# A change to a kernel

A Trainium2 kernel in raw Bass. Each change is traced through the code before it is run; then its result is given, and at the end why.

## The inputs

The reference program's inputs, by name, type and shape:

~~~text
x: float32 [3327, 128]
adj: float32 [3327, 3327]
L0_gnn_W: float32 [128, 128]
L0_gnn_b: float32 [128]
L1_gnn_cmt_weight: float32 [4096, 1]
L1_gnn_W: float32 [128, 128]
L1_gnn_a1: float32 [128, 1]
L1_gnn_a2: float32 [128, 1]
L2_gnn_node_weight: float32 [256, 128]
L2_gnn_node_bias: float32 [128]
L2_gnn_edge_weight: float32 [128, 128]
L2_gnn_edge_bias: float32 [128]
L3_gnn_gat_W: float32 [3, 128, 128]
L3_gnn_gat_a: float32 [3, 256, 1]
L3_gnn_edge_Wih: float32 [384, 128]
L3_gnn_edge_Whh: float32 [384, 128]
L3_gnn_edge_bih: float32 [384]
L3_gnn_edge_bhh: float32 [384]
L3_gnn_node_Wih: float32 [384, 128]
L3_gnn_node_Whh: float32 [384, 128]
L3_gnn_node_bih: float32 [384]
L3_gnn_node_bhh: float32 [384]
~~~

## The kernel

This version passes the check below. Parts that the changes do not touch are left out, as marked.

~~~python
from contextlib import ExitStack
import concourse.bass as bass
from concourse import mybir
from concourse.alu_op_type import AluOpType as ALU
ACT = mybir.ActivationFunctionType
AX = mybir.AxisListType
F32, BF16, F16, F8, I8, I32 = (mybir.dt.float32, mybir.dt.bfloat16, mybir.dt.float16, mybir.dt.float8e4,
                               mybir.dt.int8, mybir.dt.int32)
N, F = 3327, 128
P = 128
TILES = -(-N // P)
NP = TILES * P
GROUPS = TILES // 2
GW = 2 * P
CHUNKS = GROUPS
CW = 2 * GW
HEADS = 3
ALPHA = 0.2
EPS = 1e-5
FAR = -1e30
MAX_WIDTH = 512
BLOCKS = [(o, min(MAX_WIDTH, NP - o)) for o in range(0, NP, MAX_WIDTH)]
NB = len(BLOCKS)
BT = MAX_WIDTH // P
G3 = 3 * F
VR = 6 * HEADS
WIN = 128.0
WINDOWS = 14
HW_ = HEADS * WINDOWS
ROUND64 = 1.5 * 2.0 ** 23
SPAN = 40.0
def program(nc, d, out):
    ctx = ExitStack()
    with ctx:
        def sb(name, shape, dt=F32):
            return ctx.enter_context(nc.sbuf_tensor(name, shape, dt))
        def sem(name):
            return ctx.enter_context(nc.semaphore(name))
# ... lines 39 to 42 left out
        es_flat = es[:].rearrange("p t f -> p (t f)")
        shared = sb("shared", [P, NP])
        ring = sb("ring", [P, CHUNKS, CW])
        ring_flat = ring[:].rearrange("p c w -> p (c w)")
        arena = sb("arena", [P, TILES * NP // 4])
        def piece(space, at, width):
            return space[:, at:at + width]
        pos8 = arena[:].bitcast(F8).rearrange("p (t n) -> p t n", t=TILES)
        E = [piece(arena, k * NP, NP) for k in range(3)]
        rows = [piece(ring_flat, 0, NP), piece(ring_flat, NP, NP), piece(arena, 3 * NP, NP)]
        half_ = lambda space, k: space[:, k * NP // 2:(k + 1) * NP // 2].bitcast(BF16)
        tops = [half_(es_flat, 0), half_(arena, 8), half_(arena, 9)]
        below = [half_(arena, 10 + k) for k in range(3)]
        UT = shared
        nat = [shared[:], es_flat, xT[:], y[:].rearrange("p t f -> p (t f)")]
        EL = [piece(ring_flat, 0, NP), piece(ring_flat, NP, NP), es_flat, shared[:]]
        rp = xT
        mbc_general = [piece(arena, k * NP, NP) for k in (3, 4)]
        turned_general = piece(arena, 5 * NP, NP)
        x16 = shared[:].bitcast(F16).rearrange("p (t k f) -> p t k f", t=TILES, k=2)
        V = shared[:]
        wh = piece(shared, 0, TILES * P // 2).bitcast(BF16).rearrange("p (t c) -> p t c", t=TILES)
        WH_END = TILES * P // 2
        oh = piece(shared, WH_END, TILES * HW_ // 2).bitcast(BF16).rearrange("p (q c) -> p q c", c=WINDOWS)
        WS = WH_END + TILES * HW_ // 2
        T3, tw, dl, a0 = (piece(shared, WS + k * BT * HW_, BT * HW_) for k in range(4))
        ub = sb("ub", [P, 2, MAX_WIDTH])
        upb = piece(es_flat, 0, 2 * MAX_WIDTH).rearrange("p (a n) -> p a n", a=2)
        unb = piece(es_flat, 16 * F, 2 * MAX_WIDTH).rearrange("p (a n) -> p a n", a=2)
        bench = sb("bench", [P, 4 * GW])
        stage = piece(bench, 0, 2 * GW).rearrange("p (a n) -> p a n", a=2)
        scaled = piece(bench, 0, 4 * P).rearrange("p (a n) -> p a n", a=4)
        hb4 = piece(bench, 0, BT * F).rearrange("p (a f) -> p a f", a=BT)
        nm16 = piece(bench, 2 * GW, 2 * GW).bitcast(F16).rearrange("p (a n) -> p a n", a=2)[:, :, 0:MAX_WIDTH]
        Q78 = TILES * HEADS
        raw, e_, dd, idx, ctr, tt_, r1, r2, v_ = (piece(bench, k * Q78, Q78) for k in range(9))
        gscr = piece(bench, 0, 6 * TILES).rearrange("p (t r) -> p t r", r=6)
        hb = sb("hb", [P, 2, F])
        ident = sb("ident", [P, P])
# ... lines 82 to 122 left out
        MN = sb("MN", [P, TILES, HEADS])
# ... lines 124 to 127 left out
        ps = ctx.enter_context(nc.psum_tensor("ps", [P, 8, MAX_WIDTH], F32))
        ps_flat = ps[:].rearrange("p b n -> p (b n)")
        def UA(par):
            return ps[:, par, 0:GW]
        def U0(g):
            return ps_flat[:, bass.ds(g * GW, GW)]
        def Z0(par):
            return ps[:, (7, 0)[par], 0:GW].rearrange("p (a f) -> p a f", a=2)
        def GT(par):
            return ps[:, 4 + 2 * par:6 + 2 * par, :]
        V_kept = nc.dram_tensor("V_kept", [P, NP], F32, kind="Internal").ap()
# ... lines 139 to 214 left out
        u3_out = sem("u3_out")
        g3_done = sem("g3_done")
        g_out = sem("g_out")
        sw_done = sem("sw_done")
        sw_out = sem("sw_out")
        sw_turned = sem("sw_turned")
        win_step = sem("win_step")
        win_done = sem("win_done")
        mb_done = sem("mb_done")
        mb_out = sem("mb_out")
        row_in = [sem(f"row_in{s}") for s in range(3)]
# ... lines 226 to 246 left out
            def __init__(self, space):
                cells = space[:, 4 * F:16 * F].rearrange("p (k a f) -> p k a f", k=6, a=2)
                self.pre = space[:, 0:4 * F].rearrange("p (a f) -> p a f", a=2)
                self.hn, self.inn, self.rh, self.cand, self.n, self.hm = (cells[:, k] for k in range(6))
        one_space = Cells(es_flat)
        two_spaces = [Cells(ring_flat[:, 16 * F * par:16 * F * (par + 1)]) for par in range(2)]
        CONSTS = 6 + 2 * WINDOWS
        W_ALL = 16 * 19
        R2 = NB * TILES
        R3 = R2 + NB * TILES
        RELU_TILES = list(range(2, TILES, 3))
        MIN_TILES = [t for t in range(TILES) if t not in RELU_TILES]
        def Z1(k):
            return ps[:, (7, 0, 1, 2, 3, 4, 5)[k % NB], :].rearrange("p (a n) -> p a n", a=2)
        POINTS = [13 + 2 * b for b in range(NB)]
        def groups(eng, body):
            body(0, 0, 0)
            body(1, 1, 0)
            with eng.Fori(0, (GROUPS - 3) // 2) as i:
                body(i * 2 + 2, 0, i + 1)
                body(i * 2 + 3, 1, i + 1)
            body(GROUPS - 1, 0, GROUPS // 2)
        def is_(g, k):
            return isinstance(g, int) and g == k
        def either(eng, section, which):
            eng.wait_ge(flag_ready, which + 1)
            general = eng.value_load(flag[0:1, which:which + 1], min_val=0, max_val=1)
            with eng.If(general):
                section(True)
            with eng.Else():
                section(False)
        GL = 18
        def passed(eng, s):
            eng.sem_inc(s, 1)
        def ge(eng, s, value):
            if not isinstance(value, int) or value > 0:
                eng.wait_ge(s, value)
        def tiles_of(b):
            return range(b * BT, min((b + 1) * BT, TILES))
        def ring_count(base, b, t):
            return base // CHUNKS + b * (TILES // CHUNKS) + t // CHUNKS + 1
        def chunks():
            for b, (o_, w) in enumerate(BLOCKS):
                for t in range(TILES):
                    yield b * TILES + t, b, t, o_, w
        @block.sync
        def _(sp):
# ... lines 294 to 305 left out
            def nat_load(t):
                if t == 3:
                    sp.wait_ge(wprod, 1)
                if t >= 4:
                    sp.wait_ge(nat_used, t - 3)
                sp.dma_start(nat[t % 4], d["adj"][t // 2, :, t % 2]).then_inc(nat_in[t % 4], 16)
# ... lines 312 to 322 left out
            def layer2(general):
                if general:
                    for t in range(TILES):
                        sp.wait_ge(gl_ve, GL * t)
                        if t:
                            sp.wait_ge(gl_pe, 9 * t)
                        else:
                            sp.wait_ge(gl_bc, NB)
                        sp.dma_start(EL[0], d["adj"][t // 2, :, t % 2]).then_inc(gl_in, 16)
                    sp.wait_ge(gl_ve, GL * TILES)
                else:
                    sp.wait_ge(used1, TILES)
            either(sp, layer2, 1)
            def ring_load(base, n, b, t, w):
                sp.wait_ge(ring_free, base + n + 1)
                sp.dma_start(ring[:, t % CHUNKS, 0:w], d["adjB"][b, t, :, 0:w]).then_inc(ring_in[t % CHUNKS], 16)
            for n, b, t, o_, w in chunks():
                ring_load(R2, n, b, t, w)
            def kept(negative):
                if negative:
                    for n, b, t, o_, w in chunks():
                        ge(sp, nblock_used, n - 1)
                        sp.dma_start(unb[:, n % 2, 0:w], d["adjB"][b, t, :, 0:w]).then_inc(nblock_in[n % 2], 16)
                sp.wait_ge(v_out, NB)
                sp.dma_start(V_kept, V).then_inc(v_kept, 16)
            for n, b, t, o_, w in chunks():
                if b == 2 and t == CHUNKS:
                    either(sp, kept, 0)
                ring_load(R3, n, b, t, w)
            def heads(general):
                if general:
                    sp.wait_ge(win_done, NB)
                    sp.dma_start(V, V_kept).then_inc(v_back, 16)
                    for k in range(HEADS):
                        with sp.Fori(0, GROUPS) as g:
                            for tt in range(2):
                                i = k * TILES + g * 2 + tt
                                sp.wait_ge(fb_ve, i * 18 + 1)
                                passed(sp, sync_passed)
                                sp.dma_start(E[0], d["adj"][bass.ds(g, 1), :, tt].rearrange("o p n -> (o p) n")
                                             ).then_inc(fb_in, 16)
                    return
                for n in range(HEADS * TILES):
                    if n == 2:
                        sp.wait_ge(sw_done, NB)
                    ge(sp, q_ready, n - 2)
                    sp.dma_start(rows[n % 3], d["adjR"][n % TILES]).then_inc(row_in[n % 3], 16)
            sp.wait_ge(ring_free, CHUNKS + R3 + NB * TILES)
            either(sp, heads, 2)
            full = N // P
            half = full // 2
# ... lines 374 to 380 left out
        def _(pool):
# ... lines 382 to 395 left out
            g_.affine_select(out=selE4[:], in_=selE4[:], compare_op=ALU.is_ge, fill=0.0, base=2,
                             pattern=[[32, 4], [3, 2 * HEADS]], channel_multiplier=-1)
            g_.tensor_scalar(nid[:], ident[:], -1.0, 1.0, ALU.mult, ALU.add).then_inc(consts, 1)
            pool.wait_ge(fade_done, 1)
            for t in range(TILES):
# ... lines 401 to 408 left out
            def negative_pattern(negative):
                if negative:
                    for n, b, t, o_, w in chunks():
                        if t // BT == b:
                            pool.wait_ge(nblock_in[n % 2], (n // 2 + 1) * 16)
                            cut = unb[:, n % 2, (t % BT) * P:(t % BT + 1) * P]
                            g_.tensor_tensor(cut, cut, nid[:], ALU.mult).then_inc(nblock_cut, 1)
            def ring_cuts(blocks):
                for b in blocks:
                    for t in tiles_of(b):
                        pool.wait_ge(ring_in[t % CHUNKS], ring_count(R3, b, t) * 16)
                        cut = ring[:, t % CHUNKS, (t % BT) * P:(t % BT + 1) * P]
                        g_.tensor_tensor(cut, cut, nid[:], ALU.mult).then_inc(cut_ring, 1)
# ... lines 422 to 424 left out
            def heads(general):
                if general:
                    return
                for n in range(HEADS * TILES):
                    t = n % TILES
                    pool.wait_ge(row_in[n % 3], (n // 3 + 1) * 16)
                    cut = rows[n % 3][:, t * P:(t + 1) * P]
                    g_.tensor_tensor(cut, cut, nid[:], ALU.mult).then_inc(row_cut, 1)
            either(pool, heads, 2)
        @block.scalar
        def _(act):
            A_ = nc.scalar.activation
            def copy_u(seq, g, par, scale=1.0, src=None):
                act.wait_ge(u_done, seq * GROUPS + g + 1)
                act.wait_ge(z_done, seq * GROUPS + g + (2 if is_(g, 0) else 1))
                return A_(ub[:, par, 0:GW], UA(par) if src is None else src, ACT.Copy, scale=scale)
            def roots(layer):
                act.wait_ge(mv_done, layer + 1)
                A_(std[:, :], var[:, :], ACT.Sqrt, bias=epsc[:], scale=1 / F).then_inc(root, 1)
            def turn_copies(first, banks, sums=None):
                for b, (o_, w) in enumerate(BLOCKS):
                    bank = banks[b % len(banks)]
                    act.wait_ge(turned, first + b + 1)
                    if sums is None:
                        A_(xT[:, o_:o_ + w], ps[:, bank, 0:w], ACT.Copy).then_inc(xT_done, 1)
                        continue
                    real = min(w, N - o_)
                    op = A_(xT[:, o_:o_ + real], ps[:, bank, 0:real], ACT.Copy, accum_out=sums[:, b:b + 1])
                    if real < w:
                        op = A_(xT[:, o_ + real:o_ + w], ps[:, bank, real:w], ACT.Copy)
                    op.then_inc(xT_done, 1)
            for t in range(TILES):
                act.wait_ge(nat_in[t % 4], (t // 4 + 1) * 16)
                if t == 0:
                    act.wait_ge(consts, 1)
                A_(nat[t % 4], nat[t % 4], ACT.Copy, accum_out=rs[:, t:t + 1]).then_inc(summed, 1)
                act.wait_ge(summed, t + 1)
                A_(sd[:, t:t + 1], rs[:, t:t + 1], ACT.Sqrt, bias=ones[:, 0:1]).then_inc(sd_done, 1)
            groups(act, lambda g, par, n: copy_u(0, g, par, src=U0(g)).then_inc(u_out, 1))
            roots(0)
            turn_copies(0, range(4), xs7)
# ... lines 466 to 470 left out
            def layer2(general):
                if general:
                    for b, (o_, w) in enumerate(BLOCKS):
                        act.wait_ge(gl_mm, b + 1)
                        A_(shared[:, o_:o_ + w], ps[:, b, 0:w], ACT.Copy).then_inc(gl_bc, 1)
                    for t in range(TILES):
                        act.wait_ge(gl_ve, GL * t + 7)
                        A_(EL[0], EL[0], ACT.Exp, bias=zf[:, 1:2], accum_out=zf[:, 0:1]).then_inc(gl_ac, 1)
                        act.wait_ge(gl_pe, 9 * t + 8)
                        A_(ub[:, 0, 0:P], ps[:, 7, 0:P], ACT.Copy).then_inc(gl_ac, 1)
                    return
                for t in range(TILES):
# ... lines 483 to 492 left out
                def relu_pair(k):
                    act.wait_ge(rz_done, k + 1)
                    ge(act, y_done, GROUPS + k - 1)
                    for tt in range(2):
                        op = A_(hb4[:, 2 * (k % 2) + tt], Z1(k)[:, tt, 0:F], ACT.Relu, scale=rz[:, 2 * k + tt:2 * k + tt + 1])
                    op.then_inc(z_out, 1)
# ... lines 499 to 510 left out
            for b, (o_, w) in enumerate(BLOCKS):
# ... lines 512 to 514 left out
                A_(ub[:, par, 0:w], ps[:, par, 0:w], ACT.Copy)
                A_(upb[:, par, 0:w], ps[:, 2 + par, 0:w], ACT.Copy).then_inc(u2_out, 1)
            roots(2)
            def u3_copy(b):
                o_, w = BLOCKS[b]
                act.wait_ge(ring_free, CHUNKS + R3 + (b + 1) * TILES)
                ge(act, g3_done, 2 * (b - 1))
                A_(ub[:, b % 2, 0:w], ps[:, b % 2, 0:w], ACT.Copy).then_inc(u3_out, 1)
            def gru_tanh(k, w):
                act.wait_ge(pre_done, k + 1)
                A_(w.pre, w.pre, ACT.Tanh, scale=0.5).then_inc(th_done, 1)
            def gru_cand(k, w):
                act.wait_ge(cand_done, k + 1)
                A_(w.n, w.cand, ACT.Tanh).then_inc(n_done, 1)
            def edge_cell(g):
                gru_tanh(g, one_space)
                gru_cand(g, one_space)
# ... lines 532 to 535 left out
            u3_copy(1)
            for b, (o_, w) in enumerate(BLOCKS):
                act.wait_ge(v_done, b + 1)
                A_(V[:, o_:o_ + w], ps[:, 2 + b % 2, 0:w], ACT.Copy).then_inc(v_out, 1)
            act.wait_ge(est, TT_READY)
            A_(v_, tt_, ACT.Exp).then_inc(v_exp, 1)
            for b in range(2, NB):
                edge_cell(2 * b - 2)
                edge_cell(2 * b - 1)
                u3_copy(b)
            edge_cell(GROUPS - 1)
            def sums_copy(b):
                o_, w = BLOCKS[b]
                act.wait_ge(sw_done, b + 1)
                ge(act, sw_turned, b - 1)
                A_(ub[:, b % 2, 0:w], ps[:, b % 2, 0:w], ACT.Copy).then_inc(sw_out, 1)
            def point_copy(k, b, bank):
                o_, w = BLOCKS[b]
                act.wait_ge(mb_done, k * NB + b + 1)
                A_(tops[k][:, o_:o_ + w], ps[:, bank, 0:w], ACT.Copy).then_inc(mb_out, 1)
            for b in range(NB):
                sums_copy(b)
                if b >= 2:
                    point_copy(0, b - 2, 6 + b % 2)
            point_copy(0, NB - 2, 6 + NB % 2)
            point_copy(0, NB - 1, 6 + (NB + 1) % 2)
            def heads(general):
                if general:
                    for k in range(HEADS):
                        for s in range(2):
                            for b, (o_, w) in enumerate(BLOCKS):
                                j = (k * 2 + s) * NB + b
                                act.wait_ge(fb_mm, j + 1)
                                A_(mbc_general[s][:, o_:o_ + w], ps[:, j % 2, 0:w], ACT.Copy).then_inc(fb_bc, 1)
                        with act.Fori(0, GROUPS) as g:
                            for tt in range(2):
                                i = k * TILES + g * 2 + tt
                                act.wait_ge(fb_ve, i * 18 + 9)
                                passed(act, sync_passed)
                                A_(E[1], E[1], ACT.Exp, bias=zf[:, 1:2], accum_out=zf[:, 0:1]).then_inc(fb_ac, 1)
                                act.wait_ge(fb_pe, i * 9 + 8)
                                passed(act, sync_passed)
                                A_(ub[:, 0, 0:P], ps[:, 7, 0:P], ACT.Copy).then_inc(fb_ac, 1)
                    return
                def weights(k, t):
                    n = k * TILES + t
                    ge(act, row_used, n - 2)
                    act.wait_ge(lowered, n + 1)
                    A_(E[n % 3], below[n % 3], ACT.Exp, bias=tt_[:, t * HEADS + k:t * HEADS + k + 1], scale=-WIN).then_inc(e_exp, 1)
                def sums_out(k):
                    for b, (o_, w) in enumerate(BLOCKS):
                        if b == 0:
                            act.wait_ge(row_used, (k + 1) * TILES)
                            ge(act, zh_done, k * NB)
                        A_(UT[:, o_:o_ + w], ps[:, b, 0:w], ACT.Copy).then_inc(ut_out, 1)
                for k in range(HEADS):
                    for t in range(TILES):
                        if t == 2 and k:
                            sums_out(k - 1)
                        if t in POINTS and k + 1 < HEADS:
                            point_copy(k + 1, POINTS.index(t), 7)
                        weights(k, t)
                sums_out(HEADS - 1)
            either(act, heads, 2)
            def copies4(g):
                act.wait_ge(u7_done, g + 1)
                ge(act, g3_done, GROUPS + g - 1)
                A_(ub[:, g % 2, 0:GW], UA(g % 2), ACT.Copy, scale=1.0 / HEADS).then_inc(u7_out, 1)
                if g >= 2:
                    gru_cand(GROUPS + g - 2, two_spaces[g % 2])
                if g >= 1:
                    gru_tanh(GROUPS + g - 1, two_spaces[1 - g % 2])
# ... lines 608 to 614 left out
        def _(pe):
# ... lines 616 to 624 left out
            def product(seq, g, par, w, Z):
                pe.wait_ge(u_out, seq * GROUPS + g + 1)
                pe.wait_ge(z_out, seq * GROUPS + g + (2 if is_(g, 0) else 1))
                for tt in range(2):
                    last = mm(Z(par)[:, tt], lhsT=ub[:, par, tt * P:(tt + 1) * P], rhs=w, start=True, stop=True)
                last.then_inc(z_done, 1)
            def turn(first, before, banks):
                for b, (o_, w) in enumerate(BLOCKS):
                    pe.wait_ge(x_done, first + (o_ + w) // P)
                    if b >= len(banks):
                        pe.wait_ge(xT_done, before + b + 1 - len(banks))
                    for q in range(w // P):
                        last = nc.tensor.transpose(ps[:, banks[b % len(banks)], q * P:(q + 1) * P], x[:, o_ // P + q], ident[:])
                    last.then_inc(turned, 1)
# ... lines 639 to 643 left out
                    def itself():
                        mm(ps[:, b, at:at + P], lhsT=scaled[:, t % 4], rhs=ident[:], start=False, stop=False)
# ... lines 646 to 654 left out
            pe.wait_ge(small, MIN_READY)
            mm(ps[0:1, 7, 2 * P:3 * P], lhsT=fin[:, 0:1], rhs=ident[:], start=True, stop=True).then_inc(flag_row, 1)
            pe.wait_ge(flag_ready, 1)
            groups(pe, lambda g, par, n: product(0, g, par, W0[:], Z0))
# ... lines 659 to 664 left out
            for b, (o_, w) in enumerate(BLOCKS):
                mm(ps[:, b, 0:w], lhsT=w12[:, 0:1].to_broadcast([P, P]), rhs=xT[:, o_:o_ + w], start=True,
                   stop=True).then_inc(f1_done, 1)
                if b == 1:
                    pe.wait_ge(small, FM_READY)
                    nc.tensor.transpose(ps[0:2, 7, P:2 * P], fm, ident[:]).then_inc(span_turned, 1)
                if b == 3:
                    pe.wait_ge(small, FR_READY)
                    mm(ps[:, 7, 2 * P:2 * P + 2], lhsT=ones[0:2, :], rhs=fr[:, 2:4], start=True, stop=True).then_inc(span_spread, 1)
            def layer2(general):
                if general:
# ... lines 676 to 682 left out
                    for t in range(TILES):
# ... lines 684 to 695 left out
                        pe.wait_ge(gl_ac, 2 * t + 2)
                        mm(ps[:, 7, P:2 * P], lhsT=ub[:, 0, 0:P], rhs=W1[:], start=True, stop=True).then_inc(gl_pe, 1)
                    pe.wait_ge(gl_ve, GL * TILES)
                    pe.sem_inc(z_done, GROUPS)
# ... lines 700 to 754 left out
            def gate_products(k, e, u, cut, xcut):
                ge(pe, g_out, k - 1)
                par = k % 2
                for tt in range(2):
                    ut = u[:, cut + tt * P:cut + (tt + 1) * P]
                    ht = xT[:, xcut + tt * P:xcut + (tt + 1) * P]
                    gt = GT(par)[:, tt]
                    mm(gt[:, G3:4 * F], lhsT=ht, rhs=gru[:, 2 * e + 1, 2 * F:], start=True, stop=True)
                    mm(gt[:, 2 * F:G3], lhsT=ut, rhs=gru[:, 2 * e, 2 * F:], start=True, stop=True)
                    mm(gt[:, 0:2 * F], lhsT=ut, rhs=gru[:, 2 * e, 0:2 * F], start=True, stop=False)
                    last = mm(gt[:, 0:2 * F], lhsT=ht, rhs=gru[:, 2 * e + 1, 0:2 * F], start=False, stop=True)
                last.then_inc(g3_done, 1)
            def edge_gates(g):
                pe.wait_ge(u3_out, g // 2 + 1)
                gate_products(g, 0, ub[:, g // 2 % 2], g % 2 * GW, g * GW)
            def dense4(b, between):
                o_, w = BLOCKS[b]
                for t in range(TILES):
                    if b == 0:
                        pe.wait_ge(x_done, 2 * TILES + t + 1)
                    if t == 0:
                        ge(pe, u3_out, b - 1)
                    if t in tiles_of(b):
                        pe.wait_ge(cut_ring, t + 1)
                    else:
                        pe.wait_ge(ring_in[t % CHUNKS], ring_count(R3, b, t) * 16)
                    mm(ps[:, b % 2, 0:w], lhsT=x[:, t], rhs=ring[:, t % CHUNKS, 0:w], start=(t == 0),
                       stop=(t == TILES - 1)).then_inc(ring_free, 1)
                    if t in between:
                        between[t]()
# ... lines 785 to 817 left out
            def turn_maxima():
                pe.wait_ge(est, MX_READY)
                nc.tensor.transpose(ps[0:HEADS, 3, 0:P], mx3[:], ident[:]).then_inc(tiny, 1)
            def spread_maxima():
                pe.wait_ge(est, M0_READY)
                mm(ps[:, 3, P:P + HEADS], lhsT=ones[0:HEADS, :], rhs=dm[:], start=True, stop=True).then_inc(tiny, 1)
            def turn_range():
                pe.wait_ge(est, RANGE_READY)
                nc.tensor.transpose(ps[0:1, 3, 2 * P:3 * P], rmax[:], ident[:]).then_inc(tiny, 1)
            dense4(2, {2: turn_maxima, 4: spread_maxima, 8: turn_range, 12: lambda: edge_gates(2), 20: lambda: edge_gates(3)})
            for b in range(3, NB):
                dense4(b, {4: lambda b=b: edge_gates(2 * b - 2), 14: lambda b=b: edge_gates(2 * b - 1)})
            edge_gates(GROUPS - 1)
            def window_sums(b):
                o_, w = BLOCKS[b]
                if b < 2:
                    pe.wait_ge(u3_out, NB)
                else:
                    pe.wait_ge(sw_out, b - 1)
                for t in range(TILES):
                    last = mm(ps[:, b % 2, 0:w], lhsT=wh[:, t], rhs=pos8[:, t, o_:o_ + w], start=(t == 0),
                              stop=(t == TILES - 1))
                last.then_inc(sw_done, 1)
            def turn_sums(b):
                pe.wait_ge(sw_out, b + 1)
                ge(pe, win_done, b - 1)
                for tt, t in enumerate(tiles_of(b)):
                    last = nc.tensor.transpose(ps[:, 2 + b % 2, tt * P:(tt + 1) * P], ub[:, b % 2, tt * P:(tt + 1) * P], ident[:])
                last.then_inc(sw_turned, 1)
            def spread_points(k, b, bank, before):
                if k == 0:
                    pe.wait_ge(win_done, b + 1)
                    pe.wait_ge(g_out, GROUPS)
                ge(pe, mb_out, before)
                for tt, t in enumerate(tiles_of(b)):
                    last = mm(ps[:, bank, tt * P:(tt + 1) * P], lhsT=MN[:, t, k:k + 1].to_broadcast([P, P]), rhs=ident[:],
                              start=True, stop=True)
                last.then_inc(mb_done, 1)
            pe.wait_ge(est, WH_READY)
            for b in range(NB):
                window_sums(b)
                if b >= 1:
                    turn_sums(b - 1)
                if b >= 3:
                    spread_points(0, b - 3, 6 + (b - 3) % 2, b - 4)
            turn_sums(NB - 1)
            for b in range(NB - 3, NB):
                spread_points(0, b, 6 + b % 2, b - 1)
            def heads(general):
                if general:
                    pe.wait_ge(v_back, 16)
                    pe.wait_ge(win_done, NB)
                    pe.wait_ge(mb_out, NB)
                    for k in range(HEADS):
                        for s in range(2):
# ... lines 873 to 879 left out
                        with pe.Fori(0, GROUPS) as g:
                            for tt in range(2):
# ... lines 882 to 892 left out
                                pe.wait_ge(fb_ac, i * 2 + 2)
                                mm(ps[:, 7, P:2 * P], lhsT=ub[:, 0, 0:P], rhs=gW[:, k], start=True, stop=True).then_inc(fb_pe, 1)
                    return
                def head_product(k, b, bank):
                    pe.wait_ge(ut_out, k * NB + b + 1)
                    if bank == 7:
                        ge(pe, zh_out, k * NB + b)
                        pe.wait_ge(mb_out, min(k + 2, HEADS) * NB)
                    for tt, t in enumerate(tiles_of(b)):
                        last = mm(ps[:, bank, tt * P:(tt + 1) * P], lhsT=UT[:, t * P:(t + 1) * P], rhs=gW[:, k], start=True,
                                  stop=True)
                    last.then_inc(zh_done, 1)
                for k in range(HEADS):
                    for t in range(TILES):
                        n = k * TILES + t
                        pe.wait_ge(q_ready, n + 1)
                        for b, (o_, w) in enumerate(BLOCKS):
                            if t == 0 and k:
                                pe.wait_ge(ut_out, (k - 1) * NB + b + 1)
                            elif t == 0:
                                if b == 0:
                                    pe.wait_ge(win_done, NB)
                                    pe.wait_ge(mb_out, NB)
                            last = mm(ps[:, b, 0:w], lhsT=x[:, t], rhs=E[n % 3][:, o_:o_ + w], start=(t == 0), stop=(t == TILES - 1))
                        last.then_inc(row_used, 1)
                        if k and 1 <= t <= NB:
                            head_product(k - 1, t - 1, 7)
                        if t + 4 in POINTS and k + 1 < HEADS:
                            if k:
                                pe.wait_ge(zh_out, k * NB)
# ... lines 923 to 928 left out
            def node_gates(g):
                pe.wait_ge(u7_out, g + 1)
                gate_products(GROUPS + g, 1, ub[:, g % 2], 0, g * GW)
# ... lines 932 to 941 left out
        def _(ve):
            v = nc.vector
            steps = [0]
            def step(ins):
                ins.then_inc(small, 1)
                steps[0] += 1
                ve.wait_ge(small, steps[0])
# ... lines 949 to 961 left out
            def tile(a, t):
                return a[:, bass.ds(t, 1)].rearrange("p o f -> p (o f)")
            def column(a, t):
                return a[:, bass.ds(t, 1)]
            def column2(a, g):
                return a[:, bass.ds(g * 2, 2)]
            def scan(t):
                ve.wait_ge(summed, t + 1)
                v.tensor_reduce(mn[:, t:t + 1], nat[t % 4], AX.X, ALU.min)
                v.tensor_tensor(hb[:, t % 2], nat[t % 4][:, t * P:(t + 1) * P], ident[:], ALU.mult).then_inc(nat_used, 1)
                ve.wait_ge(sd_done, t + 1)
                v.reciprocal(D[:, t:t + 1], sd[:, t:t + 1]).then_inc(D_done, 1)
                ve.wait_ge(D_done, t + 1)
                if t >= 4:
                    ve.wait_ge(ring_free, CHUNKS + (t - 3) * NB)
                v.tensor_scalar(scaled[:, t % 4], x[:, t], D[:, t:t + 1], None, ALU.mult).then_inc(xs_done, 1)
                ve.wait_ge(nat_used, t + 1)
                v.tensor_reduce(dg[:, t:t + 1], hb[:, t % 2], AX.X, ALU.add).then_inc(diag_done, 1)
            def pattern(t):
                for b, (o_, w) in enumerate(BLOCKS):
                    n = t * NB + b
                    ve.wait_ge(ring_in[n % CHUNKS], (n // CHUNKS + 1) * 16)
                    v.tensor_scalar(pos8[:, t, o_:o_ + w], ring[:, n % CHUNKS, 0:w], 0.0, None, ALU.is_gt,
                                    saturate=False).then_inc(pos_done, 1)
# ... lines 986 to 996 left out
            def statistics(layer, g):
                ve.wait_ge(y_done, layer * GROUPS + g + 1)
                passed(ve, vector_passed)
                for tt in range(2):
                    op = v.bn_stats(tile(stats, g * 2 + tt), tile(y, g * 2 + tt))
                op.then_inc(st_done, 1)
# ... lines 1003 to 1016 left out
            def finish0(g, par, n):
                ve.wait_ge(z_done, 2 + g + 1)
                for tt in range(2):
                    op = v.scalar_tensor_tensor(hb[:, tt], Z0(par)[:, tt], column(D, g * 2 + tt), b0[:], ALU.mult, ALU.add)
                op.then_inc(z_out, 1)
                ve.wait_ge(z_out, 2 + g + 1)
                v.scalar_tensor_tensor(y[:, bass.ds(g * 2, 2)], hb[:], 0.0, x[:, bass.ds(g * 2, 2)], ALU.max,
                                       ALU.add).then_inc(y_done, 1)
                statistics(0, g)
# ... lines 1026 to 1054 left out
                    def then(ins):
                        ins.then_inc(gl_ve, 1)
                        n_[0] += 1
                        ve.wait_ge(gl_ve, n_[0])
# ... lines 1059 to 1081 left out
                def cut_scores(t):
                    if t in MIN_TILES:
                        ge(ve, used1, t - 3)
                        v.tensor_scalar(EL[t % 4], rp[:], gap[:, t:t + 1], None, ALU.min).then_inc(low1, 1)
                def weigh(t):
                    ve.wait_ge(exp1, t + 1)
                    v.tensor_tensor(EL[t % 4], EL[t % 4], pos8[:, t], ALU.mult).then_inc(q1, 1)
# ... lines 1089 to 1095 left out
                def inverse(k):
                    ve.wait_ge(z_done, 2 + GROUPS + k + 1)
                    v.reciprocal(rz[:, 2 * k:2 * k + 2], Z1(k)[:, :, F]).then_inc(rz_done, 1)
                def finish1(k):
                    ve.wait_ge(z_out, 2 + GROUPS + k + 1)
                    v.tensor_tensor(y[:, 2 * k:2 * k + 2], hb4[:, 2 * (k % 2):2 * (k % 2) + 2], x[:, 2 * k:2 * k + 2],
                                    ALU.add).then_inc(y_done, 1)
                    ve.wait_ge(y_done, GROUPS + k + 1)
                    for tt in range(2):
                        op = v.bn_stats(stats[:, 2 * k + tt], y[:, 2 * k + tt])
                    op.then_inc(st_done, 1)
# ... lines 1107 to 1114 left out
            def split_x(c):
                cut = slice(2 * c, 2 * c + 2)
                v.tensor_copy(x16[:, cut, 0], x[:, cut]).then_inc(x16_done, 1)
                ve.wait_ge(x16_done, 2 * c + 1)
                v.tensor_tensor(x16[:, cut, 1], x[:, cut], x16[:, cut, 0], ALU.subtract).then_inc(x16_done, 1)
# ... lines 1120 to 1133 left out
                def negative_copy(b):
                    o_, w = BLOCKS[b]
                    ve.wait_ge(ring_free, CHUNKS + R2 + (b + 1) * TILES)
                    ge(ve, z2_done, b - 1)
                    v.tensor_copy(unb[:, b % 2, 0:w], ps[:, 4 + b % 2, 0:w]).then_inc(un_out, 1)
# ... lines 1139 to 1169 left out
            def gru_a(k, e, w):
                ve.wait_ge(g3_done, k + 1)
                ge(ve, gru_done, k if e == 0 else max(k - 1, GROUPS))
                bias = gb[:, e].rearrange("p a f -> p (a f)")
                gt = GT(k % 2)
                def b_(lo, hi):
                    return bias[:, None, lo:hi].to_broadcast([P, 2, hi - lo])
                v.tensor_tensor(w.pre, gt[:, :, 0:2 * F], b_(0, 2 * F), ALU.add).then_inc(pre_done, 1)
                v.tensor_tensor(w.hn, gt[:, :, G3:4 * F], b_(G3, 4 * F), ALU.add)
                v.tensor_tensor(w.inn, gt[:, :, 2 * F:G3], b_(2 * F, G3), ALU.add).then_inc(g_out, 1)
            def gru_b(k, w):
                ve.wait_ge(th_done, k + 1)
                ve.wait_ge(g_out, k + 1)
                v.scalar_tensor_tensor(w.rh, w.pre[:, :, 0:F], 1.0, w.hn, ALU.add, ALU.mult).then_inc(gv, 1)
                ve.wait_ge(gv, k * 4 + 1)
                v.scalar_tensor_tensor(w.cand, w.rh, 0.5, w.inn, ALU.mult, ALU.add).then_inc(cand_done, 1)
            def gru_c(k, g, w, base):
                ve.wait_ge(n_done, k + 1)
                v.tensor_tensor(w.hm, x[:, 2 * g:2 * g + 2], w.n, ALU.subtract).then_inc(gv, 1)
                ve.wait_ge(gv, k * 4 + 2)
                v.scalar_tensor_tensor(w.rh, w.pre[:, :, F:2 * F], 1.0, w.hm, ALU.add, ALU.mult).then_inc(gv, 1)
                ve.wait_ge(gv, k * 4 + 3)
                v.scalar_tensor_tensor(w.hn, w.rh, 0.5, w.n, ALU.mult, ALU.add).then_inc(gv, 1)
                ve.wait_ge(gv, k * 4 + 4)
                for tt in range(2):
                    t = 2 * g + tt
                    op = v.scalar_tensor_tensor(y[:, t], w.hn[:, tt], dg[:, t:t + 1], base[:, t], ALU.mult, ALU.add)
                op.then_inc(gru_done, 1)
            def edge_cell(g):
                gru_a(g, 0, one_space)
                gru_b(g, one_space)
                gru_c(g, g, one_space, x)
            def negative_pattern(negative):
                if negative:
                    for n, b, t, o_, w in chunks():
                        if t // BT == b:
                            ve.wait_ge(nblock_cut, t + 1)
                        else:
                            ve.wait_ge(nblock_in[n % 2], (n // 2 + 1) * 16)
                        ge(ve, nblock_used, n - 1)
                        v.tensor_scalar(nm16[:, n % 2, 0:w], unb[:, n % 2, 0:w], 0.0, None, ALU.is_lt).then_inc(nblock_mask, 1)
            edge_cell(0)
            edge_cell(1)
            either(ve, negative_pattern, 0)
            done = [0]
            def then(ins):
                ins.then_inc(est, 1)
                done[0] += 1
                ve.wait_ge(est, done[0])
            def by_head(a):
                return a.rearrange("p (t k) -> p t k", k=HEADS)
            def each_tile(a):
                return a[:, None, :].to_broadcast([P, TILES, HEADS])
# ... lines 1223 to 1262 left out
                for h in range(HEADS):
                    op = v.tensor_tensor(to[:, :, h], oh.rearrange("p (t k) c -> p t k c", k=HEADS)[:, :, h],
                                         by_head(pieces[:, k])[:, :, h:h + 1].to_broadcast([P, TILES, WINDOWS]), ALU.mult)
            then(op)
            check(done[0], WH_READY)
            then(v.tensor_scalar(raw, idx, -float(WINDOWS), None, ALU.add))
            for g in range(2, GROUPS):
                edge_cell(g)
            wsteps = [0]
            def wstep(ins):
                ins.then_inc(win_step, 1)
                wsteps[0] += 1
                ve.wait_ge(win_step, wsteps[0])
            for b in range(NB):
# ... lines 1277 to 1279 left out
                count = wcount[:, None, :].to_broadcast([P, q, WINDOWS])
                ve.wait_ge(sw_turned, b + 1)
                for tt in range(len(ts)):
                    op = v.tensor_reduce(T3[:, tt * HW_:(tt + 1) * HW_],
# ... lines 1284 to 1292 left out
                wstep(v.tensor_reduce(zw[:, 2, 0:q], rows_(tw), AX.X, ALU.add))
                wstep(v.tensor_scalar(zw[:, 2, 0:q], zw[:, 2, 0:q], DOWN, DOWN, ALU.mult, ALU.mult))
                wstep(v.tensor_tensor(zw[:, 1, 0:q], zw[:, 1, 0:q], zw[:, 2, 0:q], ALU.add))
                wstep(v.tensor_scalar(zw[:, 1, 0:q], zw[:, 1, 0:q], TINY, None, ALU.max))
                v.reciprocal(rzh[:, ts.start:ts.stop].rearrange("p t k -> p (t k)"), zw[:, 1, 0:q])
                v.tensor_copy(MN[:, ts.start:ts.stop], top.rearrange("p (t k) -> p t k", k=HEADS)).then_inc(win_done, 1)
            def heads(general):
                if general:
                    ve.wait_ge(win_done, NB)
                    nthen = lambda ins: ins.then_inc(fb_ve, 1)
                    nthen(v.memset(zf[:, 3:4], 0.0))
                    for k in range(HEADS):
                        for s in range(2):
                            ve.wait_ge(fb_bc, (k * 2 + s + 1) * NB)
                            op = v.scalar_tensor_tensor(mbc_general[s], mbc_general[s], ALPHA, mbc_general[s], ALU.mult, ALU.max)
# ... lines 1308 to 1313 left out
                                def after(n):
                                    ve.wait_ge(fb_ve, at + n)
# ... lines 1316 to 1347 left out
                def lower(n):
                    k, t = divmod(n, TILES)
                    if t == 0:
                        ve.wait_ge(mb_out, (k + 1) * NB)
                    ge(ve, e_exp, n - 2)
                    v.tensor_scalar(below[n % 3], tops[k], raw[:, t * HEADS + k:t * HEADS + k + 1], 0.0, ALU.add,
                                    ALU.max).then_inc(lowered, 1)
                def weigh(k, t):
                    n = k * TILES + t
                    ve.wait_ge(e_exp, n + 1)
                    ve.wait_ge(row_cut, n + 1)
                    v.tensor_tensor(E[n % 3], E[n % 3], rows[n % 3], ALU.mult).then_inc(q_ready, 1)
                def add_head(k, b, bank):
                    ve.wait_ge(zh_done, k * NB + b + 1)
                    for tt, t in enumerate(tiles_of(b)):
                        z_ = ps[:, bank, tt * P:(tt + 1) * P]
                        if k == 0:
                            op = v.tensor_scalar(es[:, t], z_, rzh[:, t, k:k + 1], None, ALU.mult)
                        else:
                            op = v.scalar_tensor_tensor(es[:, t], z_, rzh[:, t, k:k + 1], es[:, t], ALU.mult, ALU.add)
                    op.then_inc(zh_out, 1)
                lower(0)
                lower(1)
                for k in range(HEADS):
                    for t in range(TILES):
                        if k * TILES + t + 2 < HEADS * TILES:
                            lower(k * TILES + t + 2)
                        weigh(k, t)
                        if k and 2 <= t < 2 + NB:
                            add_head(k - 1, t - 2, 7)
                for b in range(NB):
                    if b == 0:
                        ve.wait_ge(zh_out, (HEADS - 1) * NB)
                    add_head(HEADS - 1, b, (7, 0, 1, 2, 3, 4, 5)[b])
                ve.wait_ge(zh_out, HEADS * NB)
            either(ve, heads, 2)
            ve.sem_inc(es_done, 1)
            def node_stats(g):
                ve.wait_ge(gru_done, GROUPS + g + 1)
                for tt in range(2):
                    op = v.bn_stats(stats[:, 2 * g + tt], y[:, 2 * g + tt])
                op.then_inc(st_done, 1)
            def node_c(g):
                gru_c(GROUPS + g, g, two_spaces[g % 2], y)
            def node_b(g):
                gru_b(GROUPS + g, two_spaces[g % 2])
# ... lines 1394 to 1407 left out
def check(got, want):
    assert got == want, (got, want)
MIN_READY = 9
FM_READY = 16
FR_READY = 18
GAP_READY = 20
XSB_READY = 25
GS_READY = 37
MX_READY = 3
M0_READY = 8
RANGE_READY = 15
TT_READY = 16
WH_READY = 23
DOWN = 2.718281828459045 ** -64
TINY = 1e-37
FAINT = 1e-36
def kernel(**inputs):
# ... lines 1425 to 1427 left out
    def get(name):
        return np.asarray(inputs[name])
# ... lines 1430 to 1456 left out
    d = {k[3:]: nc.dram_tensor(k, a.shape, mybir.dt.from_np(a.dtype), kind="ExternalInput").ap()
         for k, a in arrays.items()}
    out = nc.dram_tensor("out", (N, F), F32, kind="ExternalOutput").ap()
# ... lines 1460 to 1462 left out
~~~

## The check

Each version is built for the chip and then run in the instruction-level simulator with its race detector on. The run must end, and the outputs must be finite and agree with the reference within bounds. A version can fail by a data race, a semaphore race, a deadlock, NaN or inf, wrong values, a read of memory that it has not written, or a refusal by the build. The simulator fills memory that was never written with NaN and refuses most reads of bytes that still belong to an earlier tile.

## Change 1, to the kernel above

~~~diff
--- before.py
+++ after.py
@@ -49,9 +49,9 @@
             return space[:, at:at + width]
         pos8 = arena[:].bitcast(F8).rearrange("p (t n) -> p t n", t=TILES)
         E = [piece(arena, k * NP, NP) for k in range(3)]
-        rows = [piece(ring_flat, 0, NP), piece(ring_flat, NP, NP), piece(arena, 3 * NP, NP)]
+        rows = [piece(arena, 3 * NP, NP), piece(ring_flat, 0, NP), piece(ring_flat, NP, NP)]
         half_ = lambda space, k: space[:, k * NP // 2:(k + 1) * NP // 2].bitcast(BF16)
-        tops = [half_(es_flat, 0), half_(arena, 8), half_(arena, 9)]
+        tops = [half_(shared, 0), half_(arena, 8), half_(arena, 9)]
         below = [half_(arena, 10 + k) for k in range(3)]
         UT = shared
         nat = [shared[:], es_flat, xT[:], y[:].rearrange("p t f -> p (t f)")]
@@ -69,6 +69,7 @@
         ub = sb("ub", [P, 2, MAX_WIDTH])
         upb = piece(es_flat, 0, 2 * MAX_WIDTH).rearrange("p (a n) -> p a n", a=2)
         unb = piece(es_flat, 16 * F, 2 * MAX_WIDTH).rearrange("p (a n) -> p a n", a=2)
+        binned = unb
         bench = sb("bench", [P, 4 * GW])
         stage = piece(bench, 0, 2 * GW).rearrange("p (a n) -> p a n", a=2)
         scaled = piece(bench, 0, 4 * P).rearrange("p (a n) -> p a n", a=4)
@@ -258,6 +259,9 @@
         MIN_TILES = [t for t in range(TILES) if t not in RELU_TILES]
         def Z1(k):
             return ps[:, (7, 0, 1, 2, 3, 4, 5)[k % NB], :].rearrange("p (a n) -> p a n", a=2)
+        SUMS = 3
+        POINTS0 = {b: [] for b in range(NB)}
+        POINTS0[SUMS + 1], POINTS0[SUMS + 2] = [0, 1, 2], [3, 4, 5, 6]
         POINTS = [13 + 2 * b for b in range(NB)]
         def groups(eng, body):
             body(0, 0, 0)
@@ -348,6 +352,9 @@
             for n, b, t, o_, w in chunks():
                 if b == 2 and t == CHUNKS:
                     either(sp, kept, 0)
+                if b == SUMS + 2 and t == 0:
+                    sp.wait_ge(sw_done, NB)
+                    sp.dma_start(rows[0], d["adjR"][0]).then_inc(row_in[0], 16)
                 ring_load(R3, n, b, t, w)
             def heads(general):
                 if general:
@@ -362,9 +369,7 @@
                                 sp.dma_start(E[0], d["adj"][bass.ds(g, 1), :, tt].rearrange("o p n -> (o p) n")
                                              ).then_inc(fb_in, 16)
                     return
-                for n in range(HEADS * TILES):
-                    if n == 2:
-                        sp.wait_ge(sw_done, NB)
+                for n in range(1, HEADS * TILES):
                     ge(sp, q_ready, n - 2)
                     sp.dma_start(rows[n % 3], d["adjR"][n % TILES]).then_inc(row_in[n % 3], 16)
             sp.wait_ge(ring_free, CHUNKS + R3 + NB * TILES)
@@ -539,28 +544,28 @@
                 A_(V[:, o_:o_ + w], ps[:, 2 + b % 2, 0:w], ACT.Copy).then_inc(v_out, 1)
             act.wait_ge(est, TT_READY)
             A_(v_, tt_, ACT.Exp).then_inc(v_exp, 1)
-            for b in range(2, NB):
-                edge_cell(2 * b - 2)
-                edge_cell(2 * b - 1)
-                u3_copy(b)
-            edge_cell(GROUPS - 1)
             def sums_copy(b):
                 o_, w = BLOCKS[b]
                 act.wait_ge(sw_done, b + 1)
                 ge(act, sw_turned, b - 1)
-                A_(ub[:, b % 2, 0:w], ps[:, b % 2, 0:w], ACT.Copy).then_inc(sw_out, 1)
+                A_(binned[:, b % 2, 0:w], ps[:, b % 2, 0:w], ACT.Copy).then_inc(sw_out, 1)
             def point_copy(k, b, bank):
                 o_, w = BLOCKS[b]
                 act.wait_ge(mb_done, k * NB + b + 1)
                 A_(tops[k][:, o_:o_ + w], ps[:, bank, 0:w], ACT.Copy).then_inc(mb_out, 1)
-            for b in range(NB):
-                sums_copy(b)
-                if b >= 2:
-                    point_copy(0, b - 2, 6 + b % 2)
-            point_copy(0, NB - 2, 6 + NB % 2)
-            point_copy(0, NB - 1, 6 + (NB + 1) % 2)
+            for b in range(2, NB):
+                edge_cell(2 * b - 2)
+                edge_cell(2 * b - 1)
+                for q in POINTS0[b]:
+                    point_copy(0, q, 2 + q % 2)
+                u3_copy(b)
+                if b == SUMS:
+                    for q in range(NB):
+                        sums_copy(q)
             def heads(general):
                 if general:
+                    edge_cell(GROUPS - 1)
+                    act.wait_ge(row_in[0], 16)
                     for k in range(HEADS):
                         for s in range(2):
                             for b, (o_, w) in enumerate(BLOCKS):
@@ -595,6 +600,8 @@
                         if t in POINTS and k + 1 < HEADS:
                             point_copy(k + 1, POINTS.index(t), 7)
                         weights(k, t)
+                        if (k, t) == (0, 1):
+                            edge_cell(GROUPS - 1)
                 sums_out(HEADS - 1)
             either(act, heads, 2)
             def copies4(g):
@@ -825,13 +832,10 @@
                 pe.wait_ge(est, RANGE_READY)
                 nc.tensor.transpose(ps[0:1, 3, 2 * P:3 * P], rmax[:], ident[:]).then_inc(tiny, 1)
             dense4(2, {2: turn_maxima, 4: spread_maxima, 8: turn_range, 12: lambda: edge_gates(2), 20: lambda: edge_gates(3)})
-            for b in range(3, NB):
-                dense4(b, {4: lambda b=b: edge_gates(2 * b - 2), 14: lambda b=b: edge_gates(2 * b - 1)})
-            edge_gates(GROUPS - 1)
             def window_sums(b):
                 o_, w = BLOCKS[b]
                 if b < 2:
-                    pe.wait_ge(u3_out, NB)
+                    pe.wait_ge(u3_out, SUMS + 1)
                 else:
                     pe.wait_ge(sw_out, b - 1)
                 for t in range(TILES):
@@ -842,27 +846,34 @@
                 pe.wait_ge(sw_out, b + 1)
                 ge(pe, win_done, b - 1)
                 for tt, t in enumerate(tiles_of(b)):
-                    last = nc.tensor.transpose(ps[:, 2 + b % 2, tt * P:(tt + 1) * P], ub[:, b % 2, tt * P:(tt + 1) * P], ident[:])
+                    last = nc.tensor.transpose(ps[:, 2 + b % 2, tt * P:(tt + 1) * P], binned[:, b % 2, tt * P:(tt + 1) * P], ident[:])
                 last.then_inc(sw_turned, 1)
             def spread_points(k, b, bank, before):
                 if k == 0:
-                    pe.wait_ge(win_done, b + 1)
-                    pe.wait_ge(g_out, GROUPS)
+                    pe.wait_ge(win_done, NB)
                 ge(pe, mb_out, before)
                 for tt, t in enumerate(tiles_of(b)):
                     last = mm(ps[:, bank, tt * P:(tt + 1) * P], lhsT=MN[:, t, k:k + 1].to_broadcast([P, P]), rhs=ident[:],
                               start=True, stop=True)
                 last.then_inc(mb_done, 1)
+            def gates_and_points(b):
+                between = {4: lambda: edge_gates(2 * b - 2), 14: lambda: edge_gates(2 * b - 1)}
+                for k, q in enumerate(POINTS0[b]):
+                    between[18 + 2 * k] = lambda q=q: spread_points(0, q, 2 + q % 2, q - 1)
+                return between
+            for b in range(3, SUMS + 1):
+                dense4(b, gates_and_points(b))
             pe.wait_ge(est, WH_READY)
             for b in range(NB):
                 window_sums(b)
                 if b >= 1:
                     turn_sums(b - 1)
-                if b >= 3:
-                    spread_points(0, b - 3, 6 + (b - 3) % 2, b - 4)
             turn_sums(NB - 1)
-            for b in range(NB - 3, NB):
-                spread_points(0, b, 6 + b % 2, b - 1)
+            for b in range(SUMS + 1, NB):
+                if b < SUMS + 3:
+                    pe.wait_ge(sw_out, NB)
+                dense4(b, gates_and_points(b))
+            edge_gates(GROUPS - 1)
             def heads(general):
                 if general:
                     pe.wait_ge(v_back, 16)
@@ -911,8 +922,11 @@
                                 pe.wait_ge(ut_out, (k - 1) * NB + b + 1)
                             elif t == 0:
                                 if b == 0:
-                                    pe.wait_ge(win_done, NB)
+                                    pe.wait_ge(u3_out, NB)
+                                if b == 2:
                                     pe.wait_ge(mb_out, NB)
+                                if b == 4:
+                                    pe.wait_ge(g_out, GROUPS)
                             last = mm(ps[:, b, 0:w], lhsT=x[:, t], rhs=E[n % 3][:, o_:o_ + w], start=(t == 0), stop=(t == TILES - 1))
                         last.then_inc(row_used, 1)
                         if k and 1 <= t <= NB:
@@ -1266,7 +1280,7 @@
             then(op)
             check(done[0], WH_READY)
             then(v.tensor_scalar(raw, idx, -float(WINDOWS), None, ALU.add))
-            for g in range(2, GROUPS):
+            for g in range(2, 2 * SUMS):
                 edge_cell(g)
             wsteps = [0]
             def wstep(ins):
@@ -1296,8 +1310,11 @@
                 wstep(v.tensor_scalar(zw[:, 1, 0:q], zw[:, 1, 0:q], TINY, None, ALU.max))
                 v.reciprocal(rzh[:, ts.start:ts.stop].rearrange("p t k -> p (t k)"), zw[:, 1, 0:q])
                 v.tensor_copy(MN[:, ts.start:ts.stop], top.rearrange("p (t k) -> p t k", k=HEADS)).then_inc(win_done, 1)
+            for g in range(2 * SUMS, GROUPS - 1):
+                edge_cell(g)
             def heads(general):
                 if general:
+                    edge_cell(GROUPS - 1)
                     ve.wait_ge(win_done, NB)
                     nthen = lambda ins: ins.then_inc(fb_ve, 1)
                     nthen(v.memset(zf[:, 3:4], 0.0))
@@ -1373,6 +1390,8 @@
                         if k * TILES + t + 2 < HEADS * TILES:
                             lower(k * TILES + t + 2)
                         weigh(k, t)
+                        if (k, t) == (0, 0):
+                            edge_cell(GROUPS - 1)
                         if k and 2 <= t < 2 + NB:
                             add_head(k - 1, t - 2, 7)
                 for b in range(NB):
~~~

### Trace

1. Hunks in order.
- `rows` rotates: `rows[0]` is arena 3NP..4NP, `rows[1]` and `rows[2]` are the ring halves. `tops[0]` moves from `es_flat` to the first half-NP of `shared`.
- `binned` names `unb` (`es_flat` 2048..3072).
- `SUMS = 3`; `POINTS0` gives block 4 points 0..2 and block 5 points 3..6.
- SP loads `rows[0]` before the R3 ring load (b=5, t=0); its heads loop starts at n=1.
- ACT: `sums_copy` writes `binned` after `u3_copy(3)`; point copies use banks 2/3 among the edge cells; `edge_cell(12)` moves into heads, with a `row_in[0]` wait on the general side.
- PE: window sums after dense4(3), then dense4(4..6) with points between; new waits on `u3_out`, `sw_out`, `win_done`, `mb_out`, `g_out`.
- VE: edge cells 2..5, windows, cells 6..11, and cell 12 in heads.

2. Constants: TILES=26, NP=3328, GROUPS=13, NB=7 with a last width of 256, F=128. Arena is 21632 floats = 6.5NP. No tensor is added, so space is unchanged.

3. Does `tops[0]` hit live bytes of `shared`? It covers floats 0..1664, which is exactly `wh` (`WH_END` = 26*128/2 = 1664). `oh` starts at 1664 and `T3` at 1664+546 = 2210, so neither is touched. The readers of `wh` are the matmuls of `window_sums`. `point_copy(0, q)` waits `mb_done`, behind `pe.wait_ge(win_done, NB)`, itself behind all seven turned sums. The `wh` reads are over.

4. Does `UT = shared` overwrite `tops[0]` too early? `sums_out(0)` runs at k=1, t=2 and waits `row_used` >= 26. That needs `q_ready` 26, hence `e_exp` 26, hence `lowered` 26, the last read of `tops[0]`. Closed by that chain.

5. General path: `sp.dma_start(V, V_kept)` also writes `shared`. Could point copies still be writing? SP first waits `ring_free` to its full count. In dense4(6) at t=4, `edge_gates(10)` waits `u3_out` >= 6, and ACT issues `u3_copy(5)` after point copies 3..6. The Trainium skill says ScalarE's queue is strict FIFO, and `u3_out` is incremented by the engine instruction itself on completion. So the final `ring_free` follows every point copy.

6. `binned` against the edge cells: `one_space` spans `es_flat` 0..16F = 0..2048; `binned` starts at 2048 and ends at 3072 of 3328. They are disjoint. The negative path also uses `unb`, but its readers on VE and the Pool cuts precede the `est` steps, and PE waits `WH_READY` before `window_sums`; `sums_copy` waits `sw_done`. Reuse inside: `sums_copy(2)` waits `sw_turned` >= 1, so slot 0 has been transposed. Block 6 writes 256 columns and `tiles_of(6)` reads tiles 24 and 25 only, 256 columns. The tenants are separated in time.

7. Why did `sums_copy` leave `ub`? `u3_copy(3)` leaves block 3 in `ub[:, 1]`, read by `edge_gates(6)` and `(7)` in dense4(4). `u3_copy(4)` writes `ub[:, 0]` after `g3_done` >= 6, so gates 4 and 5 have read block 2. Now `ub` is untouched by the sums, as needed.

8. `rows[0]` preload: the arena range holds `pos8` tiles 12..15. SP does `sp.wait_ge(sw_done, NB)` first, and only the last matmul of a window block increments it, so all PE reads are complete. Can this wait starve PE? Loads up to n=129 (block 4) are already issued; window sums need only dense4(3), whose last load is n=103. `sw_done` reaches 7 before dense4(4). No cycle.

9. Row counts: n=0 gives `row_in[0]` 16; n=3 waits `q_ready` >= 1, which needs `row_cut` 1 and therefore n=0 landed. n=1 and n=2 go to the ring halves after the full `ring_free`. Removing the n==2 wait is matched by the wait moved to the preload. On the general side `mbc_general[0]` is the same arena piece, and ACT holds with `act.wait_ge(row_in[0], 16)`.

10. Banks 0/1. `window_sums(0)` waits `u3_out` >= 4, so `u3_copy(2)` and `u3_copy(3)` have read both banks. For b >= 2, `sw_out` >= b-1 frees the bank. dense4(4) and dense4(5) wait `sw_out` 7; dense4(6) waits `u3_out` 5, freeing bank 0 after block 4. Both banks are released before each rewrite.

11. Banks 2/3. `turn_sums(b)` waits `win_done` >= b-1. The points wait `win_done` 7 and then `mb_out` >= q-1: point 2 needs copy 0, point 3 needs copy 1, point 6 needs copy 4. Their slots are t=18, 20, 22 in block 4 and 18..24 in block 5, all below 26, so each callback runs. `q=q` binds each point.

12. Banks in heads at k=0, t=0: b==0 waits `u3_out` 7, b==2 waits `mb_out` 7, b==4 waits `g_out` 13. Gate 12 uses banks 4-5 and gate 11 uses 6-7; each is read before `g_out` reaches 13. Later point spreads on bank 7 come at t >= 9, after that wait.

13. Does the `g_out` 13 wait deadlock? PE issues `edge_gates(12)` before heads, after `g_out` >= 11 and `u3_out` 7. VE runs lower 0, 1, 2, then `weigh(0, 0)`, needing `e_exp` 1 and `row_cut` 1; ACT gives `weights(0,0)` with no PE wait. VE then enters `edge_cell(12)`. ACT reaches its own after `weights(0, 1)`, which needs only `lowered` 2 and a vacuous `row_used`. `gru_a` needs `g3_done` 13, already issued. `g_out` reaches 13 without any `row_used`.

14. Cell order on both sides: VE 0,1 | 2..5 | windows | 6..11 | 12. ACT 2,3 | 4,5 | sums | 6,7, points | 8,9, points | 10,11 | 12. Counters `pre_done`, `th_done`, `gv` keep the same k order. In dense4(4), point 2 at t=22 needs copy 0, behind ACT cells 6 and 7, whose gates are at t=4 and t=14. Progress holds there too.

15. Cell 12's scratch in `es_flat` against `add_head`: head 0 is added at k=1, t >= 2, after VE has waited `n_done` and finished `gru_c`. ACT's last access to it is the candidate tanh, which `n_done` covers.

16. General side without the old `g_out` wait: PE's first products use banks 0/1 (`j % 2`), freed by `u3_out` 7 in `edge_gates(12)`. VE and ACT both run `edge_cell(12)` before their first general work. Parts of `heads` on PE (873 to 892) are left out, so the banks of the later steps are not printed.

17. New operands: the transposes read fp32 SBUF, the ACT copies go PSUM to SBUF, bf16 `tops[0]` lies in SBUF. All legal.

18. Weighing: no fault followed to a failure. The riskiest new access is the early `rows[0]` DMA onto `pos8`, closed by `sp.wait_ge(sw_done, NB)`; next is heads writing gate banks, closed by `pe.wait_ge(g_out, GROUPS)`. The forecast is a pass, with the residue in unprinted lines of the general branch.

Verdict before the run: it passes the check (chance of passing: 86 in 100).

### Result

The version passed the check. It also gave the right result on a Trainium2 chip.

## Why change 1 passed

A near version deadlocked:

~~~text
DeadlockException: Deadlock detected!
simulate(): machine quiescent with 46 timeline(s) still parked — deadlock:
  core 0 I-15748: parked on SemWait { wait: SyncWait { sync_type: semaphore, id: 193, ant_name: Some("g3_done"), wait_mode: sem_ge_imm, wait_value: Some(9), wait_reg: None }, receive_overhead_ns: 11 }
  core 0 I-1763: parked on SemWait { wait: SyncWait { sync_type: semaphore, id: 128, ant_name: Some("ring_free"), wait_mode: sem_ge_imm, wait_value: Some(499), wait_reg: None }, receive_overhead_ns: 0 }
[cut]
~~~

From that version to this one:

~~~diff
--- before.py
+++ after.py
@@ -557,10 +557,10 @@
                 edge_cell(2 * b - 2)
                 edge_cell(2 * b - 1)
+                for q in POINTS0[b]:
+                    point_copy(0, q, 2 + q % 2)
                 u3_copy(b)
                 if b == SUMS:
                     for q in range(NB):
                         sums_copy(q)
-                for q in POINTS0[b]:
-                    point_copy(0, q, 2 + q % 2)
             def heads(general):
                 if general:
@@ -860,5 +860,5 @@
                 between = {4: lambda: edge_gates(2 * b - 2), 14: lambda: edge_gates(2 * b - 1)}
                 for k, q in enumerate(POINTS0[b]):
-                    between[10 + 2 * k + (2 if 10 + 2 * k >= 14 else 0)] = lambda q=q: spread_points(0, q, 2 + q % 2, q - 1)
+                    between[18 + 2 * k] = lambda q=q: spread_points(0, q, 2 + q % 2, q - 1)
                 return between
             for b in range(3, SUMS + 1):
~~~

The easiest place to break was the new loop through PE, ACT and `ring_free` inside the dense blocks that carry points (4 and 5). `spread_points(0, 2, ...)` in `dense4(4)` waits `mb_out` >= 1, which is copy 0 on ACT, in the middle of the block. ACT's `u3_copy(4)` waits `CHUNKS + R3 + (b + 1) * TILES`, the end of that block. The version holds because the loop `for q in POINTS0[b]` stands before `u3_copy(b)`: copy 0 needs point 0, issued at t=18, and stands behind cells 6 and 7, whose gates PE issues at t=4 and t=14, all ahead of point 2 at t=22.

The near version put the copies after `u3_copy(b)` and point 2 at t=16. Copy 0 then waited for the end of block 4, and PE could not reach it without copy 0. The message fits in numbers. After the matmul of t=16, `ring_free` is 13 + 364 + 104 + 17 = 498, so the wait for 499 (likely SP's load n=134) parks. Gates 0 to 7 give `g3_done` 8, so the wait for 9 (likely VE's cell 8) parks.

The rule comes from the code: a copy awaited inside a block must not follow, on its in-order engine, a wait for that block's end.

The trace in hindsight. The forecast was right. Step 14 decided it: "point 2 at t=22 needs copy 0, behind ACT cells 6 and 7, whose gates are at t=4 and t=14". It did not name the competing order against `u3_copy(4)`, which the near run exposes; step 5 did use the printed order of copies before `u3_copy(5)`. Step 16 rested in part on left-out PE lines and said so; step 14's ACT order for the earlier cells also passes a gap in the print. The pass settles progress of the loops in steps 8, 13 and 14 for the path the check ran. Which side of each `either` ran is not printed, so a side that did not run stays open.

To carry over. When work is moved into the middle of a block on one engine, check that the copy it waits for does not stand, on the other engine's in-order queue, behind a wait for the end of that same block.
